# A change to a kernel

A Trainium2 kernel in raw Bass. Each change is traced through the code before it is run; then its result is given, and at the end why.

## The inputs

The reference program's inputs, by name, type and shape:

~~~text
L0_attn_a_x: float32 [8, 512, 128]
L0_attn_a_time_maa_x: float32 [128]
L0_attn_a_time_maa_w: float32 [128]
L0_attn_a_time_maa_k: float32 [128]
L0_attn_a_time_maa_v: float32 [128]
L0_attn_a_time_maa_r: float32 [128]
L0_attn_a_time_maa_g: float32 [128]
L0_attn_a_time_maa_w1: float32 [128, 160]
L0_attn_a_time_maa_w2: float32 [5, 32, 128]
L0_attn_a_time_decay: float32 [128]
L0_attn_a_time_decay_w1: float32 [128, 64]
L0_attn_a_time_decay_w2: float32 [64, 128]
L0_attn_a_time_faaaa: float32 [16, 8]
L0_attn_a_W_r: float32 [128, 128]
L0_attn_a_W_k: float32 [128, 128]
L0_attn_a_W_v: float32 [128, 128]
L0_attn_a_W_g: float32 [128, 128]
L0_attn_a_W_o: float32 [128, 128]
L0_attn_a_ln_gamma: float32 [128]
L0_attn_a_ln_beta: float32 [128]
L0_attn_b_Wq: float32 [128, 128]
L0_attn_b_Wk: float32 [128, 128]
L0_attn_b_Wv: float32 [128, 128]
L0_attn_b_Wo: float32 [128, 128]
L0_attn_b_Wqp: float32 [128, 128]
L0_attn_b_Wkp: float32 [128, 128]
L0_attn_b_lambda_raw: float32 [16]
L0_ffn_router_w: float32 [8, 128]
L0_ffn_w1: float32 [8, 256, 128]
L0_ffn_w2: float32 [8, 128, 256]
~~~

## The kernel

This version passes the check below. Parts that the changes do not touch are left out, as marked.

~~~python
from contextlib import ExitStack
import numpy as np
import concourse.bass as bass
from concourse import mybir
ALU = mybir.AluOpType
ACT = mybir.ActivationFunctionType
F32 = mybir.dt.float32
F32R = mybir.dt.float32r
BF16 = mybir.dt.bfloat16
AX_X = mybir.AxisListType.X
P = 128
NB = 8
T = 512
TC = T // P
NT = NB * TC
C = 128
H = 16
HD = C // H
NE = 8
# ... lines 20 to 23 left out
HC = 2
LN_EPS = 1e-5
GN_EPS = 1e-5 * 8 ** 2
LOWEST = -3e38
EXPERT_SHAPES = dict(router=[P, NE], w1=[P, NE * HC * P], w2=[P, NE * HC * C])
def constants():
    rows = np.arange(P)
# ... lines 31 to 44 left out
        "codes": np.tile(np.arange(NE, 0, -1, dtype=np.float32), (P, TC)),
# ... lines 46 to 53 left out
        row = 32 * n if n < 4 else 0
# ... lines 55 to 84 left out
    def wait(self, engine):
        engine.wait_ge(self.landed, self.full)
class Rows:
    def __init__(self, nc, ctx):
        def sb(name, shape):
            return ctx.enter_context(nc.sbuf_tensor(name, shape, F32))
        self.x, self.ident = sb("x_rows", [P, NT * C]), sb("identity", [P, P])
        self.minus_half, self.codes = sb("minus_half", [P, TC]), sb("expert_codes", [P, TC * NE])
# ... lines 93 to 97 left out
    x, ident, codes, sel = rows.x, rows.ident, rows.codes, aps["selections"]
    with nc.Block() as block:
        @block.sync
        def _(sp):
            sp.dma_start(x[:, 0:EARLY], aps["x"][:, 0:EARLY]).then_inc(rows.loaded, 16)
            sp.dma_start(ident[:], aps["ident"]).then_inc(rows.loaded, 16)
            mixing.load(sp, aps["rwkv_weights"], aps["columns"], sel[:, 0:64 + 3 * P], sel[:, 64 + 3 * P:64 + 7 * P])
            sp.dma_start(x[:, EARLY:], aps["x"][:, EARLY:]).then_inc(rows.rest_loaded, 16)
            sp.dma_start(codes[:], aps["codes"]).then_inc(rows.rest_loaded, 16)
            experts.load(sp, aps["router"], aps["w1"], aps["w2"])
            attention.load(sp, aps["attn_weights"], sel[:, 64 + 2 * P:64 + 3 * P], sel[:, 64 + 7 * P:64 + 8 * P],
                           aps["lambda_raw"])
        @block.vector
        def _(v):
            v.wait_ge(rows.loaded, 32)
            nc.vector.memset(rows.minus_half[:], -0.5).then_inc(rows.started, 1)
        @block.gpsimd
        def _(pool):
            pool.wait_ge(rows.started, 1)
# ... lines 117 to 119 left out
class Steps:
    def __init__(self, engine, order, call, each):
        self.engine, self.order, self.start, self.each, self.n = engine, order, call * each, each, 0
    def __call__(self, instruction):
        self.n += 1
        instruction.then_inc(self.order, 1)
        self.engine.wait_ge(self.order, self.start + self.n)
    def done(self):
        assert self.n == self.each
# ... lines 129 to 131 left out
        self.stats = sb("stats", [P, TC, 6])
        self.sums = sb("sums", [P, TC, 3])
        self.gap = sb("gap", [P, TC])
# ... lines 135 to 143 left out
        self.normed = sem("normed")
    def on_vector(self, v, b, wait_free=None):
        self.statistics(v, b)
        self.scale(v, b, wait_free)
    def statistics(self, v, b):
        nc, step = self.nc, Steps(v, self.order, b, 3)
        for t in range(TC):
            last = nc.vector.bn_stats(self.stats[:, t, :], self.x[:, bass.ds(b * T + t * P, P)])
        step(last)
        even, odd = self.stats[:, :, 0:3], self.stats[:, :, 3:6]
        nc.vector.tensor_tensor(self.sums[:], even, odd, ALU.add)
        step(nc.vector.tensor_tensor(self.gap[:], even[:, :, 1], odd[:, :, 1], ALU.subtract))
        nc.vector.tensor_scalar(self.mean[:], self.sums[:, :, 1], 0.5, None, ALU.mult)
        nc.vector.scalar_tensor_tensor(self.gap_square[:], self.gap[:], 0.25, self.gap[:], ALU.mult, ALU.mult)
        step(nc.vector.tensor_scalar(self.inner[:], self.sums[:, :, 2], 1.0 / C, LN_EPS, ALU.mult, ALU.add))
        nc.vector.tensor_tensor(self.var_eps[:], self.inner[:], self.gap_square[:],
                                ALU.add).then_inc(self.variance_ready, 1)
        step.done()
    def scale(self, v, b, wait_free=None):
        nc = self.nc
        v.wait_ge(self.rstd_ready, b + 1)
        if wait_free is not None:
            v.wait_ge(*wait_free)
        for t in range(TC):
            last = nc.vector.tensor_scalar(self.xn[:, t * P:(t + 1) * P], self.x[:, bass.ds(b * T + t * P, P)],
                                           self.mean[:, t:t + 1], self.rstd[:, t:t + 1], ALU.subtract, ALU.mult)
        last.then_inc(self.normed, 1)
    def on_pool(self, pool, b):
        pool.wait_ge(self.variance_ready, b + 1)
        self.nc.gpsimd.tensor_tensor(self.rstd[:], self.var_eps[:], self.minus_half[:, 0:TC],
                                     ALU.pow).then_inc(self.rstd_ready, 1)
def rwkv_phase(nc, x, ident, minus_half, rest_loaded, started, loads):
# ... lines 176 to 180 left out
    with ExitStack() as ctx:
        def sb(name, shape, dt=F32):
            return ctx.enter_context(nc.sbuf_tensor(f"rwkv_{name}", shape, dt))
        def ps(name, shape=(P, T), dt=F32):
            return ctx.enter_context(nc.psum_tensor(f"rwkv_{name}", list(shape), dt))
        def sem(name):
            return ctx.enter_context(nc.semaphore(f"rwkv_{name}"))
        W_LORA1, W_LORA2, W_DECAY1, W_DECAY2 = 0, 160, 800, 864
        W_K, W_VA, W_VB, W_R, W_G, W_O, W_ALL = 992, 1120, 1248, 1376, 1504, 1632, 1760
# ... lines 190 to 194 left out
        norm = Norm(nc, sb, sem, x, minus_half, started)
        xT = sb("xT", [P, T + 1])
# ... lines 197 to 211 left out
        gate = sb("gate", [P, 2, T])
# ... lines 213 to 223 left out
        ps_t, ps_v, ps_y, ps_s = ps("ps_t"), ps("ps_v"), ps("ps_y"), ps("ps_s")
# ... lines 225 to 250 left out
        added = sem("added")
        block = ctx.enter_context(nc.Block())
        @block.tensor
        def _(pe):
            mm = nc.tensor.matmul
            loads.wait(pe)
            pe.wait_ge(prepared, 1)
            def turn(b):
                pe.wait_ge(norm.normed, b + 1)
                for t in range(TC):
                    last = nc.tensor.transpose(ps_t[:, t * P:(t + 1) * P], norm.xn[:, t * P:(t + 1) * P], ident[:])
                last.then_inc(turned, 1)
# ... lines 263 to 278 left out
            def term(b, s, f, first):
# ... lines 280 to 283 left out
                rows = slice(0, 32) if f == 4 else slice(0, P)
# ... lines 285 to 356 left out
            def chunk(b, s, first=False, late=False, last=False):
                spread_v(b, s, 0, first)
                for n in range(J):
                    if not first and n < 2:
                        tail(b - 1, n)
                    if not last:
                        front(b + 1, 1 - s, n)
                    if not first and n == 0:
                        sum_k(b - 1, 1, False)
                    if not first and n >= 2:
                        tail(b - 1, n)
                    if n + 1 < J:
                        spread_v(b, s, n + 1, first)
                    if n == 5:
                        sum_k(b, 0, first)
                        sum_ruk(b, first)
# ... lines 373 to 385 left out
        def _(act):
            fn = nc.scalar.activation
            loads.wait(act)
            def wait(semaphore, value):
                act.wait_ge(semaphore, value)
# ... lines 391 to 434 left out
            def chunk(b, s, first=False, late=False, last=False):
                for n in range(J):
                    if not last:
                        front(b + 1, 1 - s, n)
                    if not first:
                        tail(b - 1, n)
# ... lines 441 to 452 left out
        def _(pool):
            tt = nc.gpsimd.tensor_tensor
            def front(b, s, slot, first=False):
                if 2 <= slot < 7:
                    f = slot - 2
                    pool.wait_ge(mixed_ready, b * 5 + f + 1)
                    if not (first and f < 2):
                        done = {0: -1, 1: 0, 2: 3, 3: 5, 4: 7}[f]
                        pool.wait_ge(prod_done, b * PROD + done)
                    tt(xf[:, (f + s) % 2, :], mixed[:, (f + s) % 2, :], xT[:, 1:T + 1], ALU.add).then_inc(xf_ready, 1)
            def weigh(b, s, n, first):
                pool.wait_ge(state_ready, b * J + n + 1)
                if not first:
                    pool.wait_ge(sum_done, b * 2 - 1 if n < 4 else b * 2)
                tt(rs[:, n, :], recept[:, s, :], state[:, n, 0:T], ALU.mult).then_inc(rs_ready, 1)
            def chunk(b, s, first=False, late=False, last=False):
                for n in range(J):
                    weigh(b, s, n, first)
                    if not last:
                        front(b + 1, 1 - s, n)
                    if n == 5 and not (late or last):
                        norm.on_pool(pool, b + 2)
# ... lines 475 to 486 left out
        def _(v):
            tt, ts, stt = nc.vector.tensor_tensor, nc.vector.tensor_scalar, nc.vector.scalar_tensor_tensor
# ... lines 489 to 517 left out
            def tail(b, s, slot):
# ... lines 519 to 535 left out
                if slot == 5:
                    v.wait_ge(s_done, b * 4 + 4)
                    v.wait_ge(y_order, o + 6)
                    rows = x[:, bass.ds(b * T, T)]
# ... lines 540 to 552 left out
            def chunk(b, s, first=False, late=False, last=False):
                for n in range(J):
                    advance(b, s, n, first)
                    if n == 1:
                        if not first:
                            v.wait_ge(s_done, b * 4 - 3)
                        stt(ruk[:], recept[:, s, :], col[:, U:U + 1], key[:, s, :], ALU.mult,
                            ALU.mult).then_inc(ruk_ready, 1)
                    scan(b, s, n, first)
                    if not first and n < 2:
                        tail(b - 1, 1 - s, n)
                    if not last:
                        front(b + 1, 1 - s, n)
                    if not first and n >= 2:
                        tail(b - 1, 1 - s, n)
                    if n == 4 and not (late or last):
                        norm.statistics(v, b + 2)
                    if n == 7 and not (late or last):
                        norm.scale(v, b + 2)
# ... lines 572 to 584 left out
def attention_phase(nc, x, ident, minus_half, started, loads):
# ... lines 586 to 590 left out
    WIDTH = [2 * P, 2 * P, 3 * P, 4 * P]
    GROUPS = ((0, 1), (2,), (3,))
    NG = len(GROUPS)
    PLACE = {0: (0, 4 * P), 1: (4 * P, 3 * P), 3: (7 * P, P), 2: (8 * P, 2 * P)}
# ... lines 595 to 600 left out
    ORDERS = {
# ... lines 602 to 612 left out
    def turn_of(kind, b, name):
        place = ORDERS[kind].index(name)
        if kind in ("start", "start1", "start2"):
# ... lines 616 to 618 left out
        if kind in ("mid", "late"):
# ... lines 620 to 622 left out
    with ExitStack() as ctx:
        def sb(name, shape, dt=F32):
            return ctx.enter_context(nc.sbuf_tensor(f"attn_{name}", shape, dt))
        def ps(name, shape, dt=F32):
            return ctx.enter_context(nc.psum_tensor(f"attn_{name}", list(shape), dt))
        def sem(name):
            return ctx.enter_context(nc.semaphore(f"attn_{name}"))
        scratch = [[nc.dram_tensor(f"attn_scratch{s}{side}", (6, HD, H, T), F32, kind="Internal").ap()
                    for side in range(2)] for s in range(2)]
        w, mean_head, mask_f32, col = loads.tiles
        W_Q, W_K, W_QP, W_KP, W_V, W_O = (n * P for n in range(6))
        mask = sb("mask", [P, P], BF16)
        ident_b = sb("ident_b", [P, P], BF16)
        norm = Norm(nc, sb, sem, x, minus_half, started)
        xT = sb("xT", [P, T])
        value = [sb(f"value{s}", [P, 3, T]) for s in range(2)]
# ... lines 639 to 650 left out
        ps_h = [ps(f"ps_h{s}", [P, 2 * T]) for s in range(2)]
# ... lines 652 to 677 left out
        block = ctx.enter_context(nc.Block())
# ... lines 679 to 691 left out
        def _(sp):
# ... lines 693 to 717 left out
        def _(pe):
            mm = nc.tensor.matmul
# ... lines 720 to 725 left out
            def front(kind, b, name):
# ... lines 727 to 739 left out
                else:
                    at = {"q": W_Q, "k": W_K, "qp": W_QP, "kp": W_KP}[name]
                    last = mm(ps_f[:], w[:, at:at + P], xT[:], start=True, stop=True)
                last.then_inc(f_done, 1)
            def scores_for_maximum(b, q, n, first):
# ... lines 745 to 749 left out
                for place, t in enumerate(GROUPS[n % NG]):
                    at, width = place * 2 * P, WIDTH[t]
# ... lines 752 to 764 left out
            def scores(b, q, p, piece, first):
# ... lines 766 to 775 left out
                if piece < 2:
                    h = 2 * p + piece
                    for j in (0, 1, 3):
                        at, width = PLACE[j]
                        last = tile(out[:, at:at + width], h, j)
                else:
                    for h in (2 * p, 2 * p + 1):
                        at = (h % 2) * 2 * P
                        last = tile(out[:, at:at + 2 * P], h, 2)
                last.then_inc(h_done, 1)
            def weigh_values(b, s, g, first, tiles):
# ... lines 787 to 790 left out
                for j in tiles:
                    at, width = PLACE[j]
# ... lines 793 to 858 left out
            def body(kind, b, s):
                for q in range(2):
                    for p in range(4):
                        for piece in range(3):
                            scores(b, q, p, piece, kind == "first" and q == 0)
                            if not (kind == "last" and q == 1):
                                at = 2 * (3 * p + piece)
# ... lines 866 to 888 left out
        def _(act):
            fn = nc.scalar.activation
# ... lines 891 to 962 left out
            def turned_copy(kind, b):
                act.wait_ge(f_done, turn_of(kind, b, "FT") + 1)
                fn(oT[:], ps_f[:], ACT.Copy).then_inc(f_free, 1)
# ... lines 966 to 1019 left out
        def _(pool):
            tt = nc.gpsimd.tensor_tensor
            def zero_above(b, g, q, p):
                wait_apart(pool, exp_done, (b * 2 + q) * PIECES + 3 * p + 3, pool_passed)
                for j in range(TC):
                    at = PLACE[j][0]
# ... lines 1026 to 1029 left out
            def squares(b):
                for s in range(2):
                    pool.wait_ge(dve_feature, b * NV + 5 + s)
                    tt(tmp[s][:], amp[s][:], amp[s][:], ALU.mult).then_inc(pool_feature, 1)
            def products(b):
                for s in range(2):
                    pool.wait_ge(act_feature, b * NA + 8 + 2 * s)
                    pool.wait_ge(dve_feature, b * NV + 7 + s)
                    for n in (1, 2):
                        tt(value[s][:, n, :], value[s][:, n, :], amp[s][:], ALU.mult).then_inc(pool_feature, 1)
            def lows(b):
                for s in range(2):
                    pool.wait_ge(dve_feature, b * NV + 9 + s)
                    tt(parts[s][:, 3:6, :], value[s][:], parts[s][:, 0:3, :].bitcast(F32), ALU.subtract).then_inc(pool_feature, 1)
# ... lines 1044 to 1074 left out
        def _(v):
            tt, ts, stt = nc.vector.tensor_tensor, nc.vector.tensor_scalar, nc.vector.scalar_tensor_tensor
            norm.on_vector(v, 0)
            loads.wait(v)
# ... lines 1079 to 1082 left out
            ts(col[:, 0:1], col[:, 1:2], LAMBDA_MAX, None, ALU.mult)
            nc.vector.tensor_copy(mask[:], mask_f32[:])
            nc.vector.tensor_copy(ident_b[:], ident[:]).then_inc(prepared, 1)
            v.wait_ge(prepared, 1)
            def front(kind, b, step, first=False):
                got = lambda other: turn_of(kind, b - 2, other) + 1
                if step == "norm":
                    norm.on_vector(v, b)
                if step == "size":
                    for s, name in enumerate(("q", "k")):
                        v.wait_ge(f_free, got(name))
                        stt(tmp[s][:], value[s][:, 0, :], -1.0, value[s][:, 0, :], ALU.mult, ALU.max).then_inc(dve_feature, 1)
                if step == "phase":
                    for s in range(2):
                        v.wait_ge(act_feature, b * NA + 3 + s)
                        stt(value[s][:, 1, :], value[s][:, 2, :], -1.0, value[s][:, 2, :], ALU.mult, ALU.max).then_inc(dve_feature, 1)
                if step == "softplus":
                    for s in range(2):
                        v.wait_ge(act_feature, b * NA + 5 + s)
                        stt(amp[s][:], value[s][:, 0, :], 0.0, tmp[s][:], ALU.max, ALU.add).then_inc(dve_feature, 1)
                if step == "amplitude":
                    for s in range(2):
                        v.wait_ge(act_feature, b * NA + 13 + s)
                        if s == 0:
                            stt(amp[s][:], amp[s][:], col[:, 0:1], tmp[s][:], ALU.mult, ALU.mult).then_inc(dve_feature, 1)
                        else:
                            tt(amp[s][:], amp[s][:], tmp[s][:], ALU.mult).then_inc(dve_feature, 1)
                if step == "high":
                    for s in range(2):
# ... lines 1112 to 1114 left out
                        nc.vector.tensor_copy(parts[s][:, 0:3, :], value[s][:]).then_inc(dve_feature, 1)
            def take_maxima(b, q, n):
                u, h = b * 2 + q, n // NG
                v.wait_ge(g_done, u * UH * NG + n + 1)
                for place, t in enumerate(GROUPS[n % NG]):
                    at = place * 2 * P
                    last = nc.vector.tensor_reduce(maxima[:, t, h:h + 1], ps_g[n % 2][:, at:at + (t + 1) * P], AX_X,
                                                   ALU.max)
                last.then_inc(g_free, 1)
            def low_maxima(name, u):
                half = int(name.endswith("b"))
                v.wait_ge(neg_max_high, u * 2 + half + 1)
                stt(neg_max[half][:, 1, :], ps_f[0:4, :], -1.0, neg_max[half][:, 0, :].bitcast(F32), ALU.mult,
                    ALU.subtract).then_inc(f_free, 1)
            def normalise(kind, b, name, g, count):
                v.wait_ge(f_done, turn_of(kind, b, name) + 1)
                rows = ps_f[:].rearrange("p (n c) -> p n c", c=32)
                nc.vector.reciprocal(inv[:], rows[:, :, HD]).then_inc(inv_ready, 1)
                v.wait_ge(inv_ready, count + 1)
                tt(o_norm[:, :, 4 * g * HD:4 * (g + 1) * HD].rearrange("p t (h d) -> p t h d", d=HD),
                   rows[:, :, 0:HD].rearrange("p (t h) d -> p t h d", t=TC),
                   inv[:].rearrange("p (t h) -> p t h", t=TC).unsqueeze(3).broadcast_to([P, TC, 4, HD]),
                   ALU.mult).then_inc(f_free, 1)
            def add_output(kind, b, of):
                v.wait_ge(f_done, turn_of(kind, b, "FW") + 1)
                rows = x[:, bass.ds(of * T, T)]
                tt(rows, rows, ps_f[:], ALU.add).then_inc(f_free, 1)
            def between(kind, b, here):
# ... lines 1143 to 1148 left out
                if here == (0, 1, 1) and not last:
                    front(kind, b + 1, "high")
                if here == (0, 1, 1) and not first:
                    normalise(kind, b, "E3", 3, b * 4 - 1)
                if here == (0, 1, 2) and ahead:
                    norm.statistics(v, b + 2)
# ... lines 1155 to 1158 left out
                if here == (0, 3, 0) and ahead:
                    norm.scale(v, b + 2)
# ... lines 1161 to 1170 left out
                if here == (1, 2, 1) and ahead:
                    front(kind, b + 2, "phase")
                if here == (1, 3, 0) and ahead:
                    front(kind, b + 2, "softplus")
                if here == (1, 3, 1):
                    normalise(kind, b, "E2", 2, b * 4 + 2)
            def body(kind, b):
                for q in range(2):
                    for p in range(4):
                        for piece in range(3):
                            if not (kind == "last" and q == 1):
                                at = 2 * (3 * p + piece)
                                for n in (at, at + 1):
                                    take_maxima(b + q, 1 - q, n)
                            between(kind, b, (q, p, piece))
            for step in ("size", "phase", "softplus", "amplitude", "high"):
                front("start", 0, step, first=True)
            for step in ("norm", "size", "phase", "softplus"):
                front("start1", 1, step)
            for n in range(UH * NG):
                take_maxima(0, 0, n)
                if n == 5 * NG - 1:
                    low_maxima("M0a", 0)
            body("first", 0)
            with v.Fori(0, NB - 3) as i:
                body("mid", i + 1)
            body("late", NB - 2)
            body("last", NB - 1)
            normalise("end", 0, "E3", 3, NB * 4 - 1)
# ... lines 1200 to 1205 stand in the diff
        def ps(name, shape=(P, 512), dt=F32):
# ... lines 1207 to 1404 stand in the diff
        rows = Rows(nc, ctx)
        with ExitStack() as until_experts:
            experts = Loaded(nc, until_experts, "experts_in", **EXPERT_SHAPES)
            with ExitStack() as until_mixing:
                mixing = Loaded(nc, until_mixing, "mixing_in", w=[P, 1760], columns=[P, 10], sums=[P, 64 + 3 * P],
                                spread=[P, 4 * P])
                load(nc, aps, rows, mixing, experts, attention)
                rwkv_phase(nc, rows.x, rows.ident, rows.minus_half, rows.rest_loaded, rows.started, mixing)
            moe_phase(nc, "moe0", rows, experts)
        attention_phase(nc, rows.x, rows.ident, rows.minus_half, rows.started, attention)
        experts = Loaded(nc, ctx, "experts_again", **EXPERT_SHAPES)
        moe_phase(nc, "moe1", rows, experts, (aps["router"], aps["w1"], aps["w2"]))
        stored = ctx.enter_context(nc.semaphore("stored"))
        with nc.Block() as block:
            @block.sync
            def _(sp):
                sp.dma_start(out, rows.x[:]).then_inc(stored, 16)
                sp.wait_ge(stored, 16)
def kernel(**inputs):
    import concourse.bacc as bacc
    from concourse.bass_utils import run_bass_kernel_spmd
    nc = bacc.Bacc("TRN2", target_bir_lowering=False, num_devices=1)
    arrays = layout(inputs)
    aps = {n: nc.dram_tensor(f"in_{n}", a.shape, F32, kind="ExternalInput").ap() for n, a in arrays.items()}
    out = nc.dram_tensor("out_rows", (P, NT * C), F32, kind="ExternalOutput").ap()
    program(nc, aps, out)
    got = run_bass_kernel_spmd(nc, [{f"in_{n}": a for n, a in arrays.items()}], core_ids=[0])
    rows = got.results[0]["out_rows"]
    return rows.reshape(P, NT, C).transpose(1, 0, 2).reshape(NB, T, C)
~~~

## The check

Each version is built for the chip and then run in the instruction-level simulator with its race detector on. The run must end, and the outputs must be finite and agree with the reference within bounds. A version can fail by a data race, a semaphore race, a deadlock, NaN or inf, wrong values, a read of memory that it has not written, or a refusal by the build. The simulator fills memory that was never written with NaN and refuses most reads of bytes that still belong to an earlier tile. The race detector takes semaphore waits and drains, with what follows from them, as order. Queue order serves between TensorE's matmuls and transposes, except in the row-tile case below; on another engine it does not order a compute instruction's write after an earlier compute instruction's read, whatever the distance. It also counts as data races, when nothing orders them, two engines on one PSUM bank and 32-partition quadrant, reads included; two matmuls from different row tiles of one tiling mode into one bank and quadrant; and two Pool instructions in which different Q7 cores both read or both write the same 16 partitions, the cores being counted from each operand's start partition. A wait on an engine's compute instruction covers its earlier compute instructions. Most reads of SBUF or PSUM bytes last written under another tensor's name are refused, padding included.

## Change 1, to the kernel above

~~~diff
--- before.py
+++ after.py
@@ -1200,6 +1200,25 @@
             add_output("end", 0, NB - 1)
 def moe_phase(nc, phase, rows, loads, sources=None):
     x, ident, minus_half, codes, started = rows.x, rows.ident, rows.minus_half, rows.codes, rows.started
+    HT = HC * T
+    GATE_STEPS = 15
+    WHEN = {
+        1: dict(stats=(0, 0), scale=(0, 0), turn=(0, 1), copies=(0, 1), route=(0, 2), gates=[(0, 2 + n) for n in range(5)],
+                fold=(0, 7)),
+        2: dict(stats=(0, 1), scale=(0, 2), turn=(0, 3), copies=(0, 4), route=(0, 4),
+                gates=[(0, 7), (1, 0), (1, 1), (1, 2), (1, 3)], fold=(1, 4)),
+    }
+    for later in range(3, NB):
+        c = later - 2
+        WHEN[later] = dict(stats=(c, 0), scale=(c, 1), turn=(c, 2), copies=(c, 3), route=(c, 3),
+                           gates=[(c, 4), (c, 5), (c, 6), (c, 7), (c + 1, 0)], fold=(c + 1, 1))
+    OUT_SLOT, ADD_SLOT = 5, 6
+    def due(stage, b, e):
+        return [c for c in WHEN if WHEN[c][stage] == (b, e)]
+    def gates_due(b, e):
+        return [(c, n) for c in WHEN for n, place in enumerate(WHEN[c]["gates"]) if place == (b, e)]
+    def pool_halves(g):
+        return (g + 1) // 2
     with ExitStack() as ctx:
         def sb(name, shape, dt=F32):
             return ctx.enter_context(nc.sbuf_tensor(f"{phase}_{name}", shape, dt))
@@ -1207,198 +1226,342 @@
             return ctx.enter_context(nc.psum_tensor(f"{phase}_{name}", list(shape), dt))
         def sem(name):
             return ctx.enter_context(nc.semaphore(f"{phase}_{name}"))
+        scratch = [nc.dram_tensor(f"{phase}_gates{s}", (NE * TC, P), F32, kind="Internal").ap() for s in range(2)]
         router, w1_cols, w2_cols = loads.tiles
         w1_high = sb("w1_high", [P, NE * HC * P], F32R)
         w1_low = sb("w1_low", [P, NE * HC * P], F32R)
+        w2_high = sb("w2_high", [P, NE * HC * C], F32R)
+        w2_low = sb("w2_low", [P, NE * HC * C], F32R)
         norm = Norm(nc, sb, sem, x, minus_half, started)
-        xT = sb("xT", [P, 2, T])
-        x_high = sb("x_high", [P, 2, T], F32R)
-        x_low = sb("x_low", [P, 2, T], F32R)
+        xT = sb("xT", [P, T])
+        x_high = sb("x_high", [P, 3, T], F32R)
+        x_low = sb("x_low", [P, 3, T], F32R)
         logits = sb("logits", [P, TC, NE])
         code = sb("code", [P, TC, NE])
         first = sb("first", [P, TC, NE])
         second = sb("second", [P, TC, NE])
         rest = sb("rest", [P, TC, NE])
         top = sb("top", [P, 4, TC])
-        share = sb("share", [P, 4, TC])
-        gate = sb("gate", [P, 2, TC, NE])
-        hidden = sb("hidden", [P, 2, HC, T])
+        gap = sb("gap_of_two", [P, TC])
+        tanh_gap = sb("tanh_gap", [P, TC])
+        share = sb("share", [P, 2, TC])
+        gate = sb("gate", [P, NE, TC])
+        gate_rows = sb("gate_rows", [NE * TC, P])
+        gate_all = sb("gate_all", [P, 2, NE, T])
+        hidden = sb("hidden", [P, 2, HT])
+        hidden_high = sb("hidden_high", [P, 2, HT], F32R)
+        hidden_low = sb("hidden_low", [P, 2, HT], F32R)
+        gated = sb("gated", [P, 2, T])
+        total = sb("total", [P, 2, T])
         ps_t = ps("ps_t")
-        ps_logits = ps("ps_logits")
-        ps_h = [[ps(f"ps_h{s}{k}") for k in range(HC)] for s in range(2)]
+        ps_r = ps("ps_r")
+        ps_h = [ps(f"ps_h{s}", (P, HT)) for s in range(2)]
         ps_y = [ps(f"ps_y{s}") for s in range(2)]
-        weights_split = sem("weights_split")
-        weight_high = sem("weight_high")
+        w1_rounded, w1_split = sem("w1_rounded"), sem("w1_split")
+        w2_rounded, w2_split = sem("w2_rounded"), sem("w2_split")
+        transposed = sem("transposed")
+        x_high_ready, x_low_ready = sem("x_high_ready"), sem("x_low_ready")
+        logits_done = sem("logits_done")
         gate_order = sem("gate_order")
-        gate_ready = sem("gate_ready")
-        transposed = sem("transposed")
-        high_ready = sem("high_ready")
-        low_ready = sem("low_ready")
-        logits_done = sem("logits_done")
-        gap_ready = sem("gap_ready")
-        exp_ready = sem("exp_ready")
-        hidden_done = sem("hidden_done")
+        tanh_ready = sem("tanh_ready")
+        second_ready = sem("second_ready")
+        gate_turned = sem("gate_turned")
+        gate_rows_ready = sem("gate_rows_ready")
+        gate_kept = sem("gate_kept")
+        gate_landed = [sem(f"gate_landed{e}") for e in range(NE)]
+        up_done = sem("up_done")
+        high_done = sem("high_done")
         gelu_done = sem("gelu_done")
-        y_done = sem("y_done")
-        y_used = sem("y_used")
+        low_by_dve, low_by_pool = sem("low_by_dve"), sem("low_by_pool")
+        down_done = sem("down_done")
+        gated_ready = sem("gated_ready")
+        summed = sem("summed")
+        out_turned = sem("out_turned")
+        added = sem("added")
         block = ctx.enter_context(nc.Block())
         @block.sync
         def _(sp):
             if sources is not None:
                 loads.load(sp, *sources)
-        @block.gpsimd
-        def _(pool):
-            with pool.Fori(0, NB) as b:
-                norm.on_pool(pool, b)
+            for c in range(NB):
+                sp.wait_ge(gate_rows_ready, c + 1)
+                sp.dma_start(scratch[c % 2], gate_rows[:]).then_inc(gate_kept, 16)
+                sp.wait_ge(gate_kept, 16 * (c + 1))
+                if c >= 2:
+                    sp.wait_ge(gated_ready, NE * (c - 1))
+                for e in range(NE):
+                    row = scratch[c % 2][e * TC:(e + 1) * TC, :].rearrange("t p -> (t p)")
+                    sp.dma_start(gate_all[:, c % 2, e, :], row.partition_broadcast(P)).then_inc(gate_landed[e], 16)
         @block.tensor
         def _(pe):
-            loads.wait(pe)
-            def turn(b):
-                pe.wait_ge(norm.normed, b + 1)
+            mm = nc.tensor.matmul
+            def turn(c):
+                pe.wait_ge(norm.normed, c + 1)
+                if c >= 1:
+                    pe.wait_ge(x_low_ready, c)
+                if c >= 4:
+                    pe.wait_ge(added, c - 3)
                 for t in range(TC):
                     last = nc.tensor.transpose(ps_t[:, t * P:(t + 1) * P], norm.xn[:, t * P:(t + 1) * P], ident[:])
                 last.then_inc(transposed, 1)
-            def route(b, s):
-                pe.wait_ge(high_ready, b + 1)
+            def route(c):
+                pe.wait_ge(x_high_ready, c + 1)
+                if c >= 1:
+                    pe.wait_ge(gate_order, (c - 1) * GATE_STEPS + 1)
                 for t in range(TC):
-                    last = nc.tensor.matmul(ps_logits[:, t * NE:(t + 1) * NE], xT[:, s, t * P:(t + 1) * P],
-                                            router[:], start=True, stop=True)
+                    last = mm(ps_r[:, t * NE:(t + 1) * NE], xT[:, t * P:(t + 1) * P], router[:], start=True, stop=True)
                 last.then_inc(logits_done, 1)
-            def up(b, s, e, wait_slot=True):
+            def fold(c):
+                pe.wait_ge(gate_order, (c + 1) * GATE_STEPS)
+                if c >= 1:
+                    pe.wait_ge(gate_rows_ready, c)
+                nc.tensor.transpose(ps_r[0:NE * TC, P:2 * P], gate[:].rearrange("p e t -> p (e t)"),
+                                    ident[:]).then_inc(gate_turned, 1)
+            def up(g):
+                c, e = g // NE, g % NE
                 if e == 0:
-                    pe.wait_ge(low_ready, b + 1)
+                    pe.wait_ge(x_low_ready, c + 1)
+                if g >= 2:
+                    pe.wait_ge(gelu_done, g - 1)
                 for k in range(HC):
-                    if wait_slot:
-                        pe.wait_ge(gelu_done, (b * NE + e - 2) * HC + k + 1)
                     cols = slice((e * HC + k) * P, (e * HC + k + 1) * P)
-                    out = ps_h[e % 2][k]
-                    nc.tensor.matmul(out[:], w1_high[:, cols], x_high[:, s, :], start=True, stop=False)
-                    nc.tensor.matmul(out[:], w1_high[:, cols], x_low[:, s, :], start=False, stop=False)
-                    nc.tensor.matmul(out[:], w1_low[:, cols], x_high[:, s, :], start=False,
-                                     stop=True).then_inc(hidden_done, 1)
-            def down(b, e, wait_slot=True):
-                pe.wait_ge(gelu_done, (b * NE + e + 1) * HC)
-                if wait_slot:
-                    pe.wait_ge(y_used, b * NE + e - 1)
+                    out = ps_h[g % 2][:, k * T:(k + 1) * T]
+                    mm(out, w1_high[:, cols], x_high[:, c % 3, :], start=True, stop=False)
+                    mm(out, w1_high[:, cols], x_low[:, c % 3, :], start=False, stop=False)
+                    last = mm(out, w1_low[:, cols], x_high[:, c % 3, :], start=False, stop=True)
+                last.then_inc(up_done, 1)
+            def down(g):
+                e, s = g % NE, g % 2
+                pe.wait_ge(high_done, g + 1)
+                if g >= 2:
+                    pe.wait_ge(gated_ready, g - 1)
+                for k in range(HC):
+                    cols = slice((e * HC + k) * C, (e * HC + k + 1) * C)
+                    high = hidden_high[:, s, k * T:(k + 1) * T]
+                    mm(ps_y[s][:], w2_high[:, cols], high, start=(k == 0), stop=False)
+                    mm(ps_y[s][:], w2_low[:, cols], high, start=False, stop=False)
+                pe.wait_ge(low_by_dve, g + 1)
+                if s == 1:
+                    pe.wait_ge(low_by_pool, pool_halves(g))
+                for k in range(HC):
+                    cols = slice((e * HC + k) * C, (e * HC + k + 1) * C)
+                    last = mm(ps_y[s][:], w2_high[:, cols], hidden_low[:, s, k * T:(k + 1) * T], start=False,
+                              stop=(k == HC - 1))
+                last.then_inc(down_done, 1)
+            def turn_out(b):
+                pe.wait_ge(summed, (b + 1) * (NE - 1))
+                pe.wait_ge(x_low_ready, min(b + 3, NB - 1) + 1)
+                if b >= 1:
+                    pe.wait_ge(added, b)
                 for t in range(TC):
-                    for k in range(HC):
-                        cols = slice((e * HC + k) * P, (e * HC + k + 1) * P)
-                        last = nc.tensor.matmul(ps_y[e % 2][:, t * P:(t + 1) * P], hidden[:, e % 2, k, t * P:(t + 1) * P],
-                                                w2_cols[:, cols], start=(k == 0), stop=(k == HC - 1))
-                last.then_inc(y_done, 1)
-            def chunk(b, s, first=False, last=False):
+                    last = nc.tensor.transpose(ps_t[:, t * P:(t + 1) * P], total[:, b % 2, t * P:(t + 1) * P], ident[:])
+                last.then_inc(out_turned, 1)
+            loads.wait(pe)
+            turn(0)
+            route(0)
+            pe.wait_ge(w1_split, 2)
+            up(0)
+            up(1)
+            fold(0)
+            pe.wait_ge(w2_split, 1)
+            for b in range(NB):
                 for e in range(NE):
-                    if e + 1 < NE:
-                        up(b, s, e + 1, wait_slot=not (first and e + 1 < 2))
-                    elif not last:
-                        up(b + 1, 1 - s, 0)
-                    down(b, e, wait_slot=not (first and e < 2))
-                    if e == 4 and not last:
-                        turn(b + 1)
-                    if e == 5 and not last:
-                        route(b + 1, 1 - s)
-            turn(0)
-            route(0, 0)
-            pe.wait_ge(weights_split, 1)
-            up(0, 0, 0, wait_slot=False)
-            chunk(0, 0, first=True)
-            with pe.Fori(0, NB // 2 - 1) as i:
-                chunk(i * 2 + 1, 1)
-                chunk(i * 2 + 2, 0)
-            chunk(NB - 1, 1, last=True)
+                    g = b * NE + e
+                    for c in due("turn", b, e):
+                        turn(c)
+                    for c in due("route", b, e):
+                        route(c)
+                    for c in due("fold", b, e):
+                        fold(c)
+                    if e == OUT_SLOT and b >= 1:
+                        turn_out(b - 1)
+                    if g + 2 < NB * NE:
+                        up(g + 2)
+                    down(g)
+            turn_out(NB - 1)
         @block.scalar
         def _(act):
-            def copies(b, s):
-                act.wait_ge(transposed, b + 1)
-                nc.scalar.copy(xT[:, s, :], ps_t[:])
-                nc.scalar.copy(x_high[:, s, :], ps_t[:]).then_inc(high_ready, 1)
-            def gap(b):
-                act.wait_ge(gap_ready, b + 1)
-                nc.scalar.activation(share[:, 0, :], share[:, 3, :], ACT.Exp).then_inc(exp_ready, 1)
-            def gelu(b, e, wait_slot=True):
-                for k in range(HC):
-                    if wait_slot and k == 0:
-                        act.wait_ge(y_done, b * NE + e - 1)
-                    act.wait_ge(hidden_done, (b * NE + e) * HC + k + 1)
-                    nc.scalar.activation(hidden[:, e % 2, k, :], ps_h[e % 2][k][:], ACT.Gelu).then_inc(gelu_done, 1)
-            def chunk(b, s, first=False, last=False):
+            fn = nc.scalar.activation
+            def copies(c):
+                act.wait_ge(transposed, c + 1)
+                if c >= 1:
+                    act.wait_ge(logits_done, c)
+                nc.scalar.copy(xT[:], ps_t[:])
+                if c >= 3:
+                    act.wait_ge(up_done, (c - 2) * NE)
+                nc.scalar.copy(x_high[:, c % 3, :], ps_t[:]).then_inc(x_high_ready, 1)
+            def halve_gap(c):
+                act.wait_ge(gate_order, c * GATE_STEPS + 9)
+                fn(tanh_gap[:], gap[:], ACT.Tanh, scale=0.5).then_inc(tanh_ready, 1)
+            def copy_gate(c):
+                act.wait_ge(gate_turned, c + 1)
+                if c >= 1:
+                    act.wait_ge(gate_kept, 16 * c)
+                nc.scalar.copy(gate_rows[:], ps_r[0:NE * TC, P:2 * P]).then_inc(gate_rows_ready, 1)
+            def gelu(g):
+                s = g % 2
+                act.wait_ge(up_done, g + 1)
+                if g >= 2:
+                    act.wait_ge(down_done, g - 1)
+                fn(hidden_high[:, s, :], ps_h[s][:], ACT.Gelu).then_inc(high_done, 1)
+                if g >= 2:
+                    act.wait_ge(low_by_dve, g - 1)
+                fn(hidden[:, s, :], ps_h[s][:], ACT.Gelu).then_inc(gelu_done, 1)
+            nc.scalar.preload_act_table_set("gelu_and_others")
+            loads.wait(act)
+            copies(0)
+            nc.scalar.copy(w1_high[:, 0:HT], w1_cols[:, 0:HT]).then_inc(w1_rounded, 1)
+            nc.scalar.copy(w1_high[:, HT:], w1_cols[:, HT:]).then_inc(w1_rounded, 1)
+            halve_gap(0)
+            nc.scalar.copy(w2_high[:], w2_cols[:]).then_inc(w2_rounded, 1)
+            copy_gate(0)
+            for b in range(NB):
                 for e in range(NE):
-                    gelu(b, e, wait_slot=not (first and e < 2))
-                    if e == 5 and not last:
-                        copies(b + 1, 1 - s)
-                    if e == 6 and not last:
-                        gap(b + 1)
-            loads.wait(act)
-            nc.scalar.copy(w1_high[:], w1_cols[:]).then_inc(weight_high, 1)
-            copies(0, 0)
-            gap(0)
-            chunk(0, 0, first=True)
-            with act.Fori(0, NB // 2 - 1) as i:
-                chunk(i * 2 + 1, 1)
-                chunk(i * 2 + 2, 0)
-            chunk(NB - 1, 1, last=True)
+                    gelu(b * NE + e)
+                    for c in due("copies", b, e):
+                        copies(c)
+                    for c, n in gates_due(b, e):
+                        if n == 3:
+                            halve_gap(c)
+                    for c in due("fold", b, e):
+                        copy_gate(c)
+        @block.gpsimd
+        def _(pool):
+            tt = nc.gpsimd.tensor_tensor
+            def low(g):
+                s = g % 2
+                pool.wait_ge(gelu_done, g + 1)
+                if g >= 2:
+                    pool.wait_ge(down_done, g - 1)
+                tt(hidden_low[:, s, T:HT], hidden[:, s, T:HT], hidden_high[:, s, T:HT].bitcast(F32),
+                   ALU.subtract).then_inc(low_by_pool, 1)
+            def accumulate(g):
+                b, e = g // NE, g % NE
+                if e == 0:
+                    return
+                pool.wait_ge(gated_ready, g + 1)
+                if e >= 2:
+                    pool.wait_ge(summed, b * (NE - 1) + e - 1)
+                tt(total[:, b % 2, :], total[:, b % 2, :], gated[:, g % 2, :], ALU.add).then_inc(summed, 1)
+            norm.on_pool(pool, 0)
+            pool.wait_ge(w2_rounded, 1)
+            tt(w2_low[:], w2_cols[:], w2_high[:].bitcast(F32), ALU.subtract).then_inc(w2_split, 1)
+            for b in range(NB):
+                for e in range(NE):
+                    g = b * NE + e
+                    for c in due("stats", b, e):
+                        norm.on_pool(pool, c)
+                    if g % 2 == 1:
+                        low(g)
+                    if g >= 1:
+                        accumulate(g - 1)
+            accumulate(NB * NE - 1)
         @block.vector
         def _(v):
-            def low(b, s):
-                v.wait_ge(high_ready, b + 1)
-                nc.vector.tensor_tensor(x_low[:, s, :], ps_t[:], x_high[:, s, :].bitcast(F32),
-                                        ALU.subtract).then_inc(low_ready, 1)
-            def gates(b, s):
-                step = Steps(v, gate_order, b, 16)
-                wide = lambda column: column.unsqueeze(2).broadcast_to([P, TC, NE])
-                tt, ts, tr = nc.vector.tensor_tensor, nc.vector.tensor_scalar, nc.vector.tensor_reduce
-                v.wait_ge(logits_done, b + 1)
-                step(nc.vector.tensor_copy(logits[:], ps_logits[:, 0:TC * NE]))
-                step(tr(top[:, 0, :], logits[:], AX_X, ALU.max))
-                for pick, value, at, left in ((first, 0, 1, logits), (second, 2, 3, rest)):
-                    step(tt(pick[:], left[:], wide(top[:, value, :]), ALU.is_equal))
-                    step(tt(code[:], pick[:], codes[:].rearrange("p (t e) -> p t e", t=TC), ALU.mult))
-                    step(tr(top[:, at, :], code[:], AX_X, ALU.max))
-                    step(tt(pick[:], code[:], wide(top[:, at, :]), ALU.is_equal))
-                    if pick is first:
-                        step(nc.vector.scalar_tensor_tensor(rest[:], first[:], LOWEST, logits[:], ALU.mult, ALU.add))
-                        step(tr(top[:, 2, :], rest[:], AX_X, ALU.max))
-                tt(share[:, 3, :], top[:, 2, :], top[:, 0, :], ALU.subtract).then_inc(gap_ready, 1)
-                v.wait_ge(exp_ready, b + 1)
-                step(ts(share[:, 1, :], share[:, 0, :], 1.0, None, ALU.add))
-                step(nc.vector.reciprocal(share[:, 1, :], share[:, 1, :]))
-                step(tt(share[:, 2, :], share[:, 0, :], share[:, 1, :], ALU.mult))
-                tt(first[:], first[:], wide(share[:, 1, :]), ALU.mult)
-                step(tt(second[:], second[:], wide(share[:, 2, :]), ALU.mult))
-                tt(gate[:, s], first[:], second[:], ALU.add).then_inc(gate_ready, 1)
-                step.done()
-                v.wait_ge(gate_ready, b + 1)
-            def add(b, s, e):
-                v.wait_ge(y_done, b * NE + e + 1)
-                if e:
-                    v.wait_ge(y_used, b * NE + e)
-                for t in range(TC):
-                    rows = x[:, bass.ds(b * T + t * P, P)]
-                    last = nc.vector.scalar_tensor_tensor(rows, ps_y[e % 2][:, t * P:(t + 1) * P],
-                                                          gate[:, s, t, e:e + 1], rows, ALU.mult, ALU.add)
-                last.then_inc(y_used, 1)
-            def chunk(b, s, last=False):
-                for e in range(NE):
-                    add(b, s, e)
-                    if not last:
-                        if e == 2:
-                            norm.on_vector(v, b + 1, (transposed, b + 1))
-                        if e == 4:
-                            low(b + 1, 1 - s)
-                        if e == 5:
-                            gates(b + 1, 1 - s)
+            tt, ts, tr = nc.vector.tensor_tensor, nc.vector.tensor_scalar, nc.vector.tensor_reduce
+            stt = nc.vector.scalar_tensor_tensor
+            wide = lambda column: column.unsqueeze(2).broadcast_to([P, TC, NE])
+            codes_by_tile = codes[:].rearrange("p (t e) -> p t e", t=TC)
+            def low_x(c):
+                v.wait_ge(x_high_ready, c + 1)
+                if c >= 3:
+                    v.wait_ge(up_done, (c - 2) * NE)
+                tt(x_low[:, c % 3, :], ps_t[:], x_high[:, c % 3, :].bitcast(F32), ALU.subtract).then_inc(x_low_ready, 1)
+            def scale(c):
+                norm.scale(v, c, (transposed, c) if c else None)
+            def gates(c, part):
+                at = c * GATE_STEPS
+                if part == 0:
+                    v.wait_ge(logits_done, c + 1)
+                    nc.vector.tensor_copy(logits[:], ps_r[:, 0:TC * NE]).then_inc(gate_order, 1)
+                    v.wait_ge(gate_order, at + 1)
+                    tr(top[:, 0, :], logits[:], AX_X, ALU.max).then_inc(gate_order, 1)
+                    v.wait_ge(gate_order, at + 2)
+                    tt(first[:], logits[:], wide(top[:, 0, :]), ALU.is_equal).then_inc(gate_order, 1)
+                if part == 1:
+                    v.wait_ge(gate_order, at + 3)
+                    tt(code[:], first[:], codes_by_tile, ALU.mult).then_inc(gate_order, 1)
+                    v.wait_ge(gate_order, at + 4)
+                    tr(top[:, 1, :], code[:], AX_X, ALU.max).then_inc(gate_order, 1)
+                    v.wait_ge(gate_order, at + 5)
+                    tt(first[:], code[:], wide(top[:, 1, :]), ALU.is_equal).then_inc(gate_order, 1)
+                if part == 2:
+                    v.wait_ge(gate_order, at + 6)
+                    stt(rest[:], first[:], LOWEST, logits[:], ALU.mult, ALU.add).then_inc(gate_order, 1)
+                    v.wait_ge(gate_order, at + 7)
+                    tr(top[:, 2, :], rest[:], AX_X, ALU.max).then_inc(gate_order, 1)
+                    v.wait_ge(gate_order, at + 8)
+                    tt(gap[:], top[:, 2, :], top[:, 0, :], ALU.subtract).then_inc(gate_order, 1)
+                    tt(second[:], rest[:], wide(top[:, 2, :]), ALU.is_equal).then_inc(gate_order, 1)
+                if part == 3:
+                    v.wait_ge(gate_order, at + 10)
+                    tt(code[:], second[:], codes_by_tile, ALU.mult).then_inc(gate_order, 1)
+                    v.wait_ge(gate_order, at + 11)
+                    tr(top[:, 3, :], code[:], AX_X, ALU.max).then_inc(gate_order, 1)
+                    v.wait_ge(tanh_ready, c + 1)
+                    ts(share[:, 0, :], tanh_gap[:], -0.5, 0.5, ALU.mult, ALU.add)
+                    ts(share[:, 1, :], tanh_gap[:], 0.5, 0.5, ALU.mult, ALU.add).then_inc(gate_order, 1)
+                if part == 4:
+                    v.wait_ge(gate_order, at + 13)
+                    if c >= 1:
+                        v.wait_ge(gate_turned, c)
+                    tt(second[:], code[:], wide(top[:, 3, :]), ALU.is_equal)
+                    tt(first[:], first[:], wide(share[:, 0, :]), ALU.mult).then_inc(gate_order, 1)
+                    v.wait_ge(gate_order, at + 14)
+                    tt(second[:], second[:], wide(share[:, 1, :]), ALU.mult).then_inc(second_ready, 1)
+                    v.wait_ge(second_ready, c + 1)
+                    tt(gate[:].rearrange("p e t -> p t e"), first[:], second[:], ALU.add).then_inc(gate_order, 1)
+            def low(g):
+                s, width = g % 2, HT if g % 2 == 0 else T
+                v.wait_ge(gelu_done, g + 1)
+                if g >= 2:
+                    v.wait_ge(down_done, g - 1)
+                tt(hidden_low[:, s, 0:width], hidden[:, s, 0:width], hidden_high[:, s, 0:width].bitcast(F32),
+                   ALU.subtract).then_inc(low_by_dve, 1)
+            def weigh(g):
+                b, e = g // NE, g % NE
+                v.wait_ge(gate_landed[e], 16 * (b + 1))
+                v.wait_ge(down_done, g + 1)
+                if e == 0:
+                    if b >= 2:
+                        v.wait_ge(out_turned, b - 1)
+                    out = total[:, b % 2, :]
+                else:
+                    done = b * (NE - 1) + e - 2
+                    if done >= 1:
+                        v.wait_ge(summed, done)
+                    out = gated[:, g % 2, :]
+                tt(out, ps_y[g % 2][:], gate_all[:, b % 2, e, :], ALU.mult).then_inc(gated_ready, 1)
+            def add(b):
+                v.wait_ge(out_turned, b + 1)
+                rows_of = x[:, b * T:(b + 1) * T]
+                tt(rows_of, rows_of, ps_t[:], ALU.add).then_inc(added, 1)
             norm.on_vector(v, 0)
             loads.wait(v)
-            v.wait_ge(weight_high, 1)
-            nc.vector.tensor_tensor(w1_low[:], w1_cols[:], w1_high[:].bitcast(F32),
-                                    ALU.subtract).then_inc(weights_split, 1)
-            low(0, 0)
-            gates(0, 0)
-            chunk(0, 0)
-            with v.Fori(0, NB // 2 - 1) as i:
-                chunk(i * 2 + 1, 1)
-                chunk(i * 2 + 2, 0)
-            chunk(NB - 1, 1, last=True)
+            low_x(0)
+            for n, cols in enumerate((slice(0, HT), slice(HT, NE * HC * P))):
+                v.wait_ge(w1_rounded, n + 1)
+                tt(w1_low[:, cols], w1_cols[:, cols], w1_high[:, cols].bitcast(F32), ALU.subtract).then_inc(w1_split, 1)
+            for part in range(5):
+                gates(0, part)
+            for b in range(NB):
+                for e in range(NE):
+                    g = b * NE + e
+                    low(g)
+                    if g >= 1:
+                        weigh(g - 1)
+                    for c in due("stats", b, e):
+                        norm.statistics(v, c)
+                    for c in due("scale", b, e):
+                        scale(c)
+                    for c in due("copies", b, e):
+                        low_x(c)
+                    for c, n in gates_due(b, e):
+                        gates(c, n)
+                    if e == ADD_SLOT and b >= 1:
+                        add(b - 1)
+            weigh(NB * NE - 1)
+            add(NB - 1)
 def program(nc, aps, out):
     with ExitStack() as ctx:
         attention = Loaded(nc, ctx, "attention_in", w=[P, 6 * P], mean_head=[P, P], mask=[P, P], columns=[P, 5])
~~~

### Trace

1. Inventory, in diff order.
   - Tables: `WHEN` gives chunk 1, 2 and 3+ their slots (b, e); `due`, `gates_due` and `pool_halves` read it.
   - Buffers: DRAM `scratch` ×2, split `w2`, `x_high/x_low` with 3 slots, `gate_rows`, `gate_all` with 2 slots, `hidden*`, `gated`, `total`.
   - PSUM: `ps_t` 1 bank, `ps_r` 1 (logits in columns 0:32, turned gates in 128:256), `ps_h` 2×2, `ps_y` 2.
   - Semaphores: new set, among them `gate_landed[e]`, one per expert, shared by all chunks.
   - SP: stores `gate_rows` to DRAM, then makes eight broadcasts per chunk.
   - PE: `turn`, `route`, `fold`, `up`, `down`, `turn_out`.
   - ACT: copies, tanh, two Gelu passes, `copy_gate`.
   - Pool: `rstd`, `w2_low`, half of `hidden_low`, `accumulate`.
   - DVE: gates in five parts, `low`, `weigh`, `add`.

2. Space. PSUM is 1+1+4+2 = 8 banks, exactly full. In SBUF the large tiles per partition are 32768 B (four weight splits), 32768 (`gate_all`), 24576 (`hidden*`), 8192 (`gated`, `total`), 14336 (`xT`, `x_high/low`). With 16384 of `x` and about 20 KiB of loaded weights this is near 150 KiB, against about 208 KiB usable. It fits.

3. Operands. `fold` has `gate` as [128, 32] and the identity as [128, 128], output [32, 128] in `ps_r[0:32, 128:256]`, 512 B inside one bank. Pool operands are all SBUF. `weigh` and `low_x` take one PSUM input each. Each `ps_h` half used by a matmul is one bank. All are legal.

4. Does the start deadlock? `fold(0)` waits `gate_order` 15. DVE reaches that through `tanh_ready` 1, which ACT gives in `halve_gap(0)` before `copy_gate(0)`. `down(0)` needs `high_done` 1, after `copy_gate(0)`. `turn(1)` at (0,1) needs `normed` 2, from `scale(1)` at (0,0), whose `variance_ready` and Pool step are both at (0,0). In a later trip, `fold(1)` at (0,7) needs `gates(1,4)` at DVE (0,6), and `low(6)` there needs `up(6)`, issued at PE (0,4). No cycle appears.

5. `ps_t`. `turn(c)` waits `x_low_ready` c, and `low_x` itself waited for ACT's copy, so both readers are covered. `turn_out(0)` at (1,5) waits `x_low_ready` 4 (chunk 3, done at (1,3)); `turn(4)` waits `added` 1, and `add(0)` is at (1,6). The bank is handed over correctly.

6. `ps_r`, chunks 0 and 1. `route(1)` at (0,2) follows `fold(0)` on PE, and it waits `x_high_ready` 2, an ACT increment later in program order than `copy_gate(0)`. `gates(1,0)` then waits `logits_done` 2. This trip is ordered.

7. `ps_r`, chunks 1 and 2. `route(2)` is at (0,4), `fold(1)` at (0,7), and `gates(2,0)` also at (0,7). Can the fold write while DVE reads the logits?
   - PE: `pe.wait_ge(gate_order, (c + 1) * GATE_STEPS)` is 30, reached by `gates(1,4)` at (0,6). The read in `gates(2,0)` itself produces 31. So the fold does not wait for that read. `gate_rows_ready` 1 concerns chunk 0.
   - DVE: `v.wait_ge(logits_done, c + 1)` is 3, from `route(2)`, earlier on PE than `fold(1)`.
   - Other DVE waits before it in (0,7): `low(7)` has `gelu_done` 8 and `down_done` 6; `weigh(6)` has `gate_landed[6]` 16, `down_done` 7, `summed` 5. `down(6)` is issued at PE (0,6), before `fold(1)`; Gelu 7 rests on `up(7)`, issued at (0,5). None covers the fold.
   - Only `gates(2,4)` at (1,3) waits `gate_turned`, too late for part 0.

8. The two accesses are the PE write to partitions 0-31, columns 128:256, and the DVE read `nc.vector.tensor_copy(logits[:], ps_r[:, 0:TC * NE])` over all partitions, columns 0:32. The columns are disjoint, but the Trainium skill's PSUM page says two engines on one bank and 32-partition quadrant collide even at disjoint columns, and that guarding must be by bank × quadrant. Here bank `ps_r`, quadrant 0, has no order either way. ACT's `copy_gate(1)` read at (0,7) is likewise unordered with this DVE read: it waits `gate_turned` 2, and DVE waits for nothing from it.

9. A middle trip: `fold(2)` and `gates(3,0)` both fall at (1,4). The fold waits 45; the read is increment 46; DVE has `down_done` 12 and `logits_done` 4, both issued on PE before the fold. The same holds for every later chunk, up to `fold(6)` and `gates(7,0)` at (5,4).

10. DRAM scratch. At c = 2 SP rewrites `scratch[0]` before its `gated_ready` wait. `gate_rows_ready` 3 follows `gates(2,4)` at (1,3), after `weigh(0..7)` waited for every chunk-0 broadcast. The rewrite is ordered.

11. `gate_landed[e]`. Can chunk 1's broadcast start before chunk 0's has been awaited? SP at c = 1 waits `gate_rows_ready` 2, which reaches back to `gates(1,4)` at (0,6), after `weigh(5)`. So e = 0 to 5 are covered, while `weigh(6)` is at (0,7) and `weigh(7)` at (1,0). So chunk 1's broadcasts may be issued before DVE has waited for 16 on `gate_landed[6]` and `[7]`. At c = 2, `gated_ready` 8 covers chunk 0 only, and `gates(2,4)` follows `weigh(10)`, so for e = 3 to 7 of chunk 1 DVE's waits may still be ahead. This is a possible semaphore race, and it needs `copy_gate(1)` and a DRAM round trip first.

12. `gate_all` and `hidden`. Slot reuse of `gate_all` at c = 2 waits `gated_ready` 8, so `weigh(7)` has read. `hidden_low` reuse waits `down_done` g−1, and `hidden` reuse on ACT waits `low_by_dve` plus, through `down_done`, `low_by_pool`. These hold.

13. Forecast. The earliest fault is the unordered pair on `ps_r` quadrant 0 at (0,7), `fold(1)` against `gates(2,0)`, repeated for each later chunk. The `gate_landed` doubt comes after a further DMA round trip and ranks second. A data race report is expected.

Verdict before the run: it fails with a data race (chance of passing: 7 in 100).

### Result

The version failed with a data race.

~~~text
PsumBankConflict: PSUM bank conflict (core 0): DVE READ(moe0_ps_r) and the earlier PE WRITE(moe0_ps_r) both use PSUM bank 1, partitions 0-31, and nothing orders them: the earlier instruction is PE instruction #450 and engine DVE is only synchronized with PE instructions through #449.
Prior Instruction I-2480 :  PE Matmult wait:S[moe0_gate_rows_ready]>=1 out=[dt.float32@moe0_ps_r_set+128:[[512, 32], [1, 128]]] in=[dt.float32@identity_set:[[128, 128], [1, 128]], dt.float32@moe0_gate_set:[[32, 128], [1, 32]]] start_tensor_calc=True stop_tensor_calc=True is_transpose=True tile_size=(128, 32) tile_position=(0, 0)  update:S[moe0_gate_turned]++1
Current Instruction I-4408 : DVE TensorCopy wait:S[moe0_logits_done]>=3 out=[dt.float32@moe0_logits_set:[[32, 128], [1, 32]]] in=[dt.float32@moe0_ps_r_set:[[512, 128], [1, 32]]]  update:S[moe0_gate_order]++1
~~~

## Trying a fix

Steps 7 and 8 found it: PE #450 is `fold(1)`; the DVE read with `moe0_logits_done` >= 3 is `gates(2, 0)`. `fold` must wait for that read, for chunks 1 and 2 only, whose next `route` precedes it. For step 11's `gate_landed` doubt an SP wait is added.

~~~diff
--- before.py
+++ after.py
@@ -1291,4 +1291,6 @@
                     sp.wait_ge(gated_ready, NE * (c - 1))
                 for e in range(NE):
+                    if c >= 1:
+                        sp.wait_ge(gate_landed[e], 16 * c)
                     row = scratch[c % 2][e * TC:(e + 1) * TC, :].rearrange("t p -> (t p)")
                     sp.dma_start(gate_all[:, c % 2, e, :], row.partition_broadcast(P)).then_inc(gate_landed[e], 16)
@@ -1313,5 +1315,5 @@
                 last.then_inc(logits_done, 1)
             def fold(c):
-                pe.wait_ge(gate_order, (c + 1) * GATE_STEPS)
+                pe.wait_ge(gate_order, (c + 1) * GATE_STEPS + int(c in (1, 2)))
                 if c >= 1:
                     pe.wait_ge(gate_rows_ready, c)
~~~

Counts 31 and 46 put the DVE reads before `fold(1)` and `fold(2)`, and so before ACT's copies too. DVE reaches them with Gelus 7 and 12 and downs 6 and 11, none behind the fold, so no deadlock appears. From chunk 3 the fold precedes the next route. The SP waits rest only on broadcasts already issued. A fault hidden so far elsewhere in the large rewrite is the main risk. Chance of passing: 85 in 100.

The patched version passed the check.

The run confirms that the version passes with both waits; it was not run on a chip. The wait at 31 and 46 cures the bank conflict. It gives up `fold(1)` and `fold(2)` overlapping the copy of the logits that opens part 0 of the next chunk's gates; the rest of part 0 may still overlap them. The `gate_landed` wait was never tested alone, so its need is not proven by a run.

## Why change 1 failed

The deciding rule is that PSUM is guarded by bank and quadrant, not by address; the message and the Trainium skill's PSUM page both give it. Before the change, logits had the bank `ps_logits` to themselves, and no turned gates were written to PSUM. The skill reports a PE write against a VectorE read as `PSUM_COLLISION` with wrong data, so a chip is harmed whenever the two overlap (not run).

The trace in hindsight. The forecast was right; steps 7 and 8 decided it, naming the pair and the missing order.

Step 1, "`due`, `gates_due` and `pool_halves` read it", is false for the last: `pool_halves` only computes `(g + 1) // 2` and does not read `WHEN`. Its "half of `hidden_low`" for Pool is false too: Pool writes columns `T:HT` for odd `g` only, a quarter of the tile, and DVE writes the rest.

Step 7, "`summed` 5", is false: for `weigh(6)`, `done` is 0 + 6 - 2 = 4.

Step 9, "up to `fold(6)` and `gates(7,0)` at (5,4)", is false: `fold(6)` is at (5,1), before `route(7)` at (5,3), so `logits_done` covers it. Of the folds, only `fold(1)` and `fold(2)` are exposed. Step 13's "repeated for each later chunk" falls likewise.

Step 11's `gate_landed` doubt is closed in the patched version: SP waits for an expert's previous broadcast before it issues the next, so the new increments are ordered after the counted ones. The failing run stopped at the bank conflict and says nothing of that doubt.

To carry over. When two products share one PSUM bank in a hand-made schedule table, list each chunk's slots and check that any two accesses by different engines to one bank and quadrant are ordered, two reads included. Recompute the table for each special row and for the general row separately.
